# A change to a kernel

A Trainium2 kernel in Tile. Each change is traced through the code before it is run; then its result is given, and at the end why.

## The reference

~~~python
import numpy as np
import jax
import jax.numpy as jnp
def _softmax(x, axis=-1):
    return jax.nn.softmax(x, axis=axis)
def _gelu(x):
    return jax.nn.gelu(x, approximate=True)
def _silu(x):
    return jax.nn.silu(x)
def _sigmoid(x):
    return jax.nn.sigmoid(x)
def _layernorm(x, axis=-1, eps=1e-5):
    m = jnp.mean(x, axis=axis, keepdims=True)
    v = jnp.var(x, axis=axis, keepdims=True)
    return (x - m) / jnp.sqrt(v + eps)
def _scatter_add(tgt, idx, src, axis=0):
    return tgt.at[idx].add(src)
def _segment_sum(src, seg, n):
    return jax.ops.segment_sum(src, seg, n)
kernel_name = 'mk_adj_resnorm_d2_adj_512_ea45e1'
def setup_inputs(seed: int = 0):
    np.random.seed(seed)
    _w = jnp.asarray
    def _rec_inputs():
        import jax
        import jax.numpy as jnp
        _gk = jax.random.key(seed)
        x = -0.0005207 + 1.001 * jax.random.normal(jax.random.fold_in(_gk, 1), (3327, 512), jnp.float32)
        _a = jax.random.bernoulli(jax.random.fold_in(_gk, 2), 0.00120228, (3327, 3327))
        _a = jnp.logical_or(_a, jnp.swapaxes(_a, -1, -2))
        _a = jnp.logical_or(_a, jnp.eye(3327, dtype=bool))
        _af = _a.astype(jnp.float32)
        adj = _af
        return x, adj
    x, adj = _rec_inputs()
    def _L0_gnn_setup():
        import jax, jax.numpy as jnp
        import numpy as np
        N, F, H, FO = (4096, 512, 4, 128)
        NEG_INF = -10000000000.0
        LRELU_ALPHA = 0.2
        key = jax.random.key(seed)
        k_x, k_a, k_w, k_as, k_an = jax.random.split(key, 5)
        X = jax.random.normal(k_x, (N, F), dtype=jnp.float32)
        A = (jax.random.uniform(k_a, (N, N)) < 0.01).astype(jnp.float32)
        A = jnp.minimum(A + jnp.eye(N, dtype=jnp.float32), 1.0)
        W = jax.random.normal(k_w, (H, F, FO), dtype=jnp.float32) * 0.05
        b = jnp.zeros((H, FO), dtype=jnp.float32)
        a_self = jax.random.normal(k_as, (H, FO), dtype=jnp.float32) * 0.05
        a_neigh = jax.random.normal(k_an, (H, FO), dtype=jnp.float32) * 0.05
        return {'X': X, 'A': A, 'W': W, 'b': b, 'a_self': a_self, 'a_neigh': a_neigh}
    _L0_gnn_all = _L0_gnn_setup()
    _L0_gnn_in = {k: v for k, v in _L0_gnn_all.items() if k in ('W', 'b', 'a_self', 'a_neigh', )}
    del _L0_gnn_all
    def _L1_gnn_setup():
        import jax, jax.numpy as jnp
        import numpy as np
        N = 6144
        D_IN = 512
        D_OUT = 512
        DENSITY = 0.005
        key = jax.random.key(seed)
        ks = jax.random.split(key, 12)
        x = jax.random.normal(ks[0], (N, D_IN), dtype=jnp.float32)
        adj_a = (jax.random.uniform(ks[1], (N, N)) < DENSITY).astype(jnp.float32)
        adj_b = (jax.random.uniform(ks[2], (N, N)) < DENSITY).astype(jnp.float32)
        W_sa = jax.random.normal(ks[3], (D_IN, D_OUT), dtype=jnp.float32) * (1.414 / np.sqrt(D_IN + D_OUT))
        a_sa = jax.random.normal(ks[4], (1, 2 * D_OUT), dtype=jnp.float32) * (1.414 / np.sqrt(1 + 2 * D_OUT))
        stdv = 1.0 / np.sqrt(D_OUT)
        W_gcnb = jax.random.uniform(ks[5], (D_IN, D_OUT), minval=-stdv, maxval=stdv, dtype=jnp.float32)
        b_gcnb = jax.random.uniform(ks[6], (D_OUT,), minval=-stdv, maxval=stdv, dtype=jnp.float32)
        s = 1.0 / np.sqrt(2 * D_IN)
        Wa = jax.random.uniform(ks[7], (1, 2 * D_IN), minval=-s, maxval=s, dtype=jnp.float32)
        ba = jax.random.uniform(ks[8], (1,), minval=-s, maxval=s, dtype=jnp.float32)
        Wb = jax.random.uniform(ks[9], (1, 2 * D_IN), minval=-s, maxval=s, dtype=jnp.float32)
        bb = jax.random.uniform(ks[10], (1,), minval=-s, maxval=s, dtype=jnp.float32)
        return {'x': x, 'adj_a': adj_a, 'adj_b': adj_b, 'W_sa': W_sa, 'a_sa': a_sa, 'W_gcnb': W_gcnb, 'b_gcnb': b_gcnb, 'Wa': Wa, 'ba': ba, 'Wb': Wb, 'bb': bb}
    _L1_gnn_all = _L1_gnn_setup()
    _L1_gnn_in = {k: v for k, v in _L1_gnn_all.items() if k in ('W_sa', 'a_sa', 'W_gcnb', 'b_gcnb', 'Wa', 'ba', 'Wb', 'bb', )}
    del _L1_gnn_all
    return {
        "x": x,
        "adj": adj,
        "L0_gnn_W": _L0_gnn_in["W"],
        "L0_gnn_b": _L0_gnn_in["b"],
        "L0_gnn_a_self": _L0_gnn_in["a_self"],
        "L0_gnn_a_neigh": _L0_gnn_in["a_neigh"],
        "L1_gnn_W_sa": _L1_gnn_in["W_sa"],
        "L1_gnn_a_sa": _L1_gnn_in["a_sa"],
        "L1_gnn_W_gcnb": _L1_gnn_in["W_gcnb"],
        "L1_gnn_b_gcnb": _L1_gnn_in["b_gcnb"],
        "L1_gnn_Wa": _L1_gnn_in["Wa"],
        "L1_gnn_ba": _L1_gnn_in["ba"],
        "L1_gnn_Wb": _L1_gnn_in["Wb"],
        "L1_gnn_bb": _L1_gnn_in["bb"],
    }
def reference(x, adj, L0_gnn_W, L0_gnn_b, L0_gnn_a_self, L0_gnn_a_neigh, L1_gnn_W_sa, L1_gnn_a_sa, L1_gnn_W_gcnb, L1_gnn_b_gcnb, L1_gnn_Wa, L1_gnn_ba, L1_gnn_Wb, L1_gnn_bb):
    import jax
    import jax.numpy as jnp
    def _L0_gnn_ref(X, A, W, b, a_self, a_neigh):
        import jax, jax.numpy as jnp
        import numpy as np
        N, F, H, FO = (4096, 512, 4, 128)
        NEG_INF = -10000000000.0
        LRELU_ALPHA = 0.2
        feats = jnp.einsum('nf,hfo->hno', X, W)
        e_s = jnp.einsum('hno,ho->hn', feats, a_self)
        e_n = jnp.einsum('hno,ho->hn', feats, a_neigh)
        logits = e_s[:, :, None] + e_n[:, None, :]
        logits = jnp.where(logits > 0, logits, LRELU_ALPHA * logits)
        logits = logits + NEG_INF * (1.0 - A)[None, :, :]
        attn = jax.nn.softmax(logits, axis=-1)
        out = jnp.einsum('hnm,hmo->hno', attn, feats)
        out = out + b[:, None, :]
        out = jnp.transpose(out, (1, 0, 2)).reshape(X.shape[0], -1)
        return jax.nn.relu(out)
    def _L1_gnn_ref(x, adj_a, adj_b, W_sa, a_sa, W_gcnb, b_gcnb, Wa, ba, Wb, bb):
        import jax, jax.numpy as jnp
        import numpy as np
        N = 6144
        D_IN = 512
        D_OUT = 512
        DENSITY = 0.005
        type_sum_a = adj_a @ x
        type_sum_b = adj_b @ x
        attn_a = jax.nn.sigmoid(jnp.concatenate([type_sum_a, x], axis=1) @ Wa.T + ba)
        attn_b = jax.nn.sigmoid(jnp.concatenate([type_sum_b, x], axis=1) @ Wb.T + bb)
        h = x @ W_sa
        Hd = h.shape[1]
        s_left = h @ a_sa[0, :Hd]
        s_right = h @ a_sa[0, Hd:]
        scores = s_left[:, None] + s_right[None, :]
        e = jnp.where(adj_a != 0, jnp.exp(-jax.nn.leaky_relu(scores, 0.01)), 0.0)
        attn = e / (jnp.sum(e, axis=1, keepdims=True) + 1e-05)
        x_a = attn @ h
        x_b = adj_b @ (x @ W_gcnb) + b_gcnb
        return jax.nn.sigmoid(attn_a * x_a + attn_b * x_b)
    x = _layernorm(x + _L0_gnn_ref(x, adj, L0_gnn_W, L0_gnn_b, L0_gnn_a_self, L0_gnn_a_neigh), axis=-1)
    x = _layernorm(x + _L1_gnn_ref(x, adj, adj, L1_gnn_W_sa, L1_gnn_a_sa, L1_gnn_W_gcnb, L1_gnn_b_gcnb, L1_gnn_Wa, L1_gnn_ba, L1_gnn_Wb, L1_gnn_bb), axis=-1)
    return x
~~~

## The kernel

This version passes the check below. Parts that the changes do not touch are left out, as marked.

~~~python
from contextlib import ExitStack
import concourse.bass as bass
import concourse.tile as tile
from concourse import mybir
from concourse.masks import make_identity
from concourse._compat import with_exitstack
F32 = mybir.dt.float32
AF = mybir.ActivationFunctionType
ALU = mybir.AluOpType
AX = mybir.AxisListType
# ... lines 11 to 18 stand in the diff
    cut = rows - rows % 16
    if cut:
# ... lines 21 to 28 stand in the diff
    xT: bass.AP,
    adj: bass.AP,
    adjT: bass.AP,
    W0: bass.AP,
    b0: bass.AP,
    a_self: bass.AP,
    a_neigh: bass.AP,
    W_sa: bass.AP,
    a_sa: bass.AP,
    W_g: bass.AP,
    b_g: bass.AP,
    Wa: bass.AP,
    ba: bass.AP,
    Wb: bass.AP,
    bb: bass.AP,
    out: bass.AP,
):
    nc = tc.nc
    N, F = x.shape
    H, _, FO = W0.shape
    KT = F // P
    NT = (N + P - 1) // P
    NFULL = N // P
    def rows(t):
        return min(P, N - t * P)
    def load_adjT(dst, t0, g, n0, nw):
        if rows(t0 + g - 1) == P:
            nc.sync.dma_start(
                dst[:, :g, :nw],
                adjT[t0 * P : (t0 + g) * P, n0 : n0 + nw].rearrange("(t p) n -> p t n", p=P),
            )
        else:
            assert g == 1
            load_rows(nc, dst[:, 0, :nw], adjT[t0 * P : N, n0 : n0 + nw], N - t0 * P)
    def groups(g):
        full = [(t, min(g, NFULL - t)) for t in range(0, NFULL, g)]
        return full + ([(NFULL, 1)] if NFULL < NT else [])
    const = ctx.enter_context(tc.tile_pool(name="const", bufs=1))
    ident = const.tile([P, P], F32, name="ident")
    make_identity(nc, ident)
    ones = const.tile([P, 32], F32, name="ones")
# ... lines 70 to 74 left out
    bias0 = const.tile([P, F], F32, name="bias0")
    nc.sync.dma_start(bias0, row_bcast(b0, F))
    bias_g = const.tile([P, F], F32, name="bias_g")
# ... lines 78 to 85 left out
    x1_pool = ctx.enter_context(tc.tile_pool(name="x1", bufs=1))
    x1 = x1_pool.tile([P, NT, F], F32, name="x1")
    def transpose_bcast(dst, col, nr):
        nc.tensor.transpose(dst, col.to_broadcast([nr, P]), ident[:nr, :nr])
    def normalise(pool, t0, tiles, stats):
        nt = len(tiles)
# ... lines 92 to 106 left out
    with tc.tile_pool(name="feats", bufs=1) as feats_pool:
        feats = feats_pool.tile([P, NT, F], F32, name="feats")
        with tc.tile_pool(name="p0", bufs=1) as p0, tc.tile_pool(name="p0s", bufs=2) as p0s, tc.tile_pool(
            name="p0ps", bufs=2, space=PSUM
        ) as ps0:
            w0 = p0.tile([P, KT, H, FO], F32, name="w0")
# ... lines 113 to 115 left out
            for s, a in enumerate((a_self, a_neigh)):
                a_row = p0s.tile([P, F], F32, tag="a_row", name=f"a_row{s}")
                nc.sync.dma_start(a_row, row_bcast(a, F))
                for k in range(KT):
                    prod = p0s.tile([P, H, FO], F32, tag="prod", name=f"prod{s}_{k}")
# ... lines 121 to 123 left out
            CH = 2 * P
            for c0 in range(0, N, CH):
                cw = min(CH, N - c0)
                xc = p0s.tile([P, KT, CH], F32, tag="xc", name=f"xc{c0}")
# ... lines 128 to 131 left out
                    pf = ps0.tile([P, F], F32, tag="pf", name=f"pf{t}")
# ... lines 133 to 140 left out
                    pr = ps0.tile([P, H, P], F32, tag="pr", name=f"pr{t}")
# ... lines 142 to 145 left out
            mx = p0.tile([P, NT, H, NC3], F32, name="mx")
            nc.vector.memset(mx, 0.0)
            MC = (N + NC3 - 1) // NC3
# ... lines 149 to 170 left out
        NB, G = 512, 4
        with tc.tile_pool(name="m0", bufs=2) as m0p, tc.tile_pool(name="m0o", bufs=1, space=PSUM) as pso, tc.tile_pool(
# ... lines 173 to 177 left out
                rr = m0p.tile([P, 2, H, NB], F32, tag="rr", name=f"rr{n0}")
# ... lines 179 to 181 left out
                        pt = pst.tile([P, H, P], F32, tag="pt", name=f"prr{t}_{s}")
# ... lines 183 to 219 left out
                sT = m0p.tile([P, NB], F32, tag="sT", name=f"sT{n0}", bufs=1)
# ... lines 221 to 223 left out
                stats = m0p.tile([P, 4, 2], F32, tag="stats", name=f"stats{n0}")
# ... lines 225 to 228 left out
                    pt = pst.tile([P, H, P], F32, tag="pt", name=f"po_t{t}")
# ... lines 230 to 241 left out
                    st6 = m0p.tile([P, 6], F32, tag="st6", name=f"st6_{t}")
# ... lines 243 to 245 left out
    hg = ctx.enter_context(tc.tile_pool(name="hg", bufs=1))
    hf = hg.tile([P, NT, F], F32, name="hf")
    gf = hg.tile([P, NT, F], F32, name="gf")
    NCOL = 6
    pc = hg.tile([P, NT, NCOL], F32, name="pc")
# ... lines 251 to 253 left out
    with tc.tile_pool(name="p1", bufs=1) as p1, tc.tile_pool(name="p1s", bufs=2) as p1s, tc.tile_pool(
        name="p1ps", bufs=2, space=PSUM
    ) as ps1:
        wsa = p1.tile([P, KT, F], F32, name="wsa")
        nc.sync.dma_start(wsa, W_sa.rearrange("(k p) o -> p k o", p=P))
        wg = p1.tile([P, KT, F], F32, name="wg")
        nc.sync.dma_start(wg, W_g.rearrange("(k p) o -> p k o", p=P))
        v1 = p1.tile([P, KT, NCOL], F32, name="v1")
        for s in range(2):
            a_row = p1s.tile([P, F], F32, tag="a_row", name=f"asa_row{s}")
            nc.sync.dma_start(a_row, row_bcast(a_sa, F, s * F))
            for k in range(KT):
                prod = p1s.tile([P, F], F32, tag="prod", name=f"sprod{s}_{k}")
                nc.vector.tensor_mul(prod, wsa[:, k], a_row)
                nc.vector.tensor_reduce(v1[:, k, s : s + 1], prod, AX.X, ALU.add)
        with nc.allow_non_contiguous_dma(reason="four vectors of 512, onto partitions"):
            for i, w in enumerate((Wa, Wb)):
                for s in range(2):
                    src = w[0:1, s * F : (s + 1) * F].rearrange("o (k p) -> p (o k)", p=P)
                    nc.sync.dma_start(v1[:, :, 2 + 2 * s + i], src)
        for t in range(NT):
            r = rows(t)
            pt = ps1.tile([P, KT, P], F32, tag="pt", name=f"x1t{t}")
            for k in range(KT):
                nc.tensor.transpose(pt[:, k, :r], x1[:r, t, k * P : (k + 1) * P], ident[:r, :r])
            xt1 = p1s.tile([P, KT, P], F32, tag="xt1", name=f"xt1_{t}")
            nc.scalar.copy(xt1[:, :, :r], pt[:, :, :r])
            pcol = ps1.tile([P, NCOL], F32, tag="pcol", name=f"pcol{t}")
            ph = ps1.tile([P, F], F32, tag="ph", name=f"ph{t}")
            pg = ps1.tile([P, F], F32, tag="pg", name=f"pg{t}")
            for k in range(KT):
                first, last = k == 0, k == KT - 1
# ... lines 286 to 295 left out
    NJ, G = 3, 4
    NB = NJ * P
    with tc.tile_pool(name="m1", bufs=2) as m1p, tc.tile_pool(name="m1o", bufs=1, space=PSUM) as pso, tc.tile_pool(
        name="m1t", bufs=2, space=PSUM
    ) as pst:
        for n0 in range(0, N, NB):
# ... lines 302 to 304 left out
            for j, t in enumerate(tiles):
                r = rows(t)
                pt = pst.tile([P, 2, P], F32, tag="pt", name=f"psr{t}")
# ... lines 308 to 310 left out
            acc = m1p.tile([P, 3, NB], F32, tag="acc", name=f"acc{n0}", bufs=1)
            nc.gpsimd.memset(acc, 0.0)
            pa = [pso.tile([P, F], F32, tag=f"pa{j}", name=f"pa{j}_{n0}") for j in range(len(tiles))]
            pb = [pso.tile([P, F], F32, tag=f"pb{j}", name=f"pb{j}_{n0}") for j in range(len(tiles))]
            for t0, g in groups(G):
                at = m1p.tile([P, G, NB], F32, tag="at", name=f"at{n0}_{t0}")
                load_adjT(at, t0, g, n0, nw)
                for t in range(t0, t0 + g):
# ... lines 319 to 327 left out
                    nc.scalar.activation(ev, ev, AF.Exp)
                    first, last = t == 0, t == NT - 1
                    for j, tn in enumerate(tiles):
                        c = slice(j * P, j * P + rows(tn))
                        nc.tensor.matmul(pa[j][: rows(tn)], e[:r, c], hf[:r, t, :], start=first, stop=last)
                        nc.tensor.matmul(
                            pb[j][: rows(tn)], at[:r, t - t0, c], gf[:r, t, :], start=first, stop=last
                        )
                    nc.vector.tensor_add(acc[:r, 0, :nw], acc[:r, 0, :nw], ev)
                    for i in range(2):
                        nc.vector.scalar_tensor_tensor(
                            acc[:r, 1 + i, :nw], a, pc[:r, t, 2 + i : 3 + i], acc[:r, 1 + i, :nw], ALU.mult, ALU.add
                        )
            stats = m1p.tile([P, 4, 2], F32, tag="stats", name=f"stats1_{n0}")
            for j, t in enumerate(tiles):
                r = rows(t)
                pd = pst.tile([P, 3], F32, tag="pt", name=f"pd1_{t}")
                for i in range(3):
                    nc.tensor.matmul(
                        pd[:r, i : i + 1], acc[:, i, j * P : j * P + r], ones[:, 0:1], start=True, stop=True
                    )
                gate = m1p.tile([P, 4], F32, tag="gate", name=f"gate{t}")
                for i in range(2):
                    nc.scalar.activation(
                        gate[:r, i : i + 1], pd[:r, 1 + i : 2 + i], AF.Sigmoid, bias=gbias[:r, t, i : i + 1]
                    )
                nc.vector.tensor_scalar_add(gate[:r, 2:3], pd[:r, 0:1], 1e-5)
                nc.vector.reciprocal(gate[:r, 2:3], gate[:r, 2:3])
                nc.vector.tensor_mul(gate[:r, 3:4], gate[:r, 0:1], gate[:r, 2:3])
                za = m1p.tile([P, F], F32, tag="za", name=f"za{t}")
                zb = m1p.tile([P, F], F32, tag="zb", name=f"zb{t}")
                nc.scalar.activation(za[:r], pa[j][:r], AF.Copy, scale=gate[:r, 3:4])
                nc.vector.tensor_add(zb[:r], pb[j][:r], bias_g[:r])
                nc.vector.scalar_tensor_tensor(za[:r], zb[:r], gate[:r, 1:2], za[:r], ALU.mult, ALU.add)
                nc.scalar.activation(za[:r], za[:r], AF.Sigmoid)
                y = x1[:r, t, :]
                nc.vector.tensor_add(y, y, za[:r])
                st6 = m1p.tile([P, 6], F32, tag="st6", name=f"st6b_{t}")
                nc.vector.bn_stats(st6[:r], y)
                nc.vector.bn_aggr(stats[:r, j, :], st6[:r])
            normalise(m1p, f"b{n0}", tiles, stats)
# ... lines 369 to 374 stand in the diff
    "adj": "adj",
    "adjT": "adj",
    "W0": "L0_gnn_W",
    "b0": "L0_gnn_b",
    "a_self": "L0_gnn_a_self",
    "a_neigh": "L0_gnn_a_neigh",
    "W_sa": "L1_gnn_W_sa",
    "a_sa": "L1_gnn_a_sa",
    "W_g": "L1_gnn_W_gcnb",
    "b_g": "L1_gnn_b_gcnb",
    "Wa": "L1_gnn_Wa",
    "ba": "L1_gnn_ba",
# ... lines 387 to 392 stand in the diff
    from concourse.bass_utils import run_bass_kernel_spmd
    nc = bacc.Bacc("TRN2", target_bir_lowering=False, num_devices=1)
# ... lines 395 to 401 stand in the diff
    out = nc.dram_tensor("out_0", shape, F32, kind="ExternalOutput").ap()
    with tile.TileContext(nc) as tc:
        gat_then_gated_gnn(tc, *args.values(), out)
    return run_bass_kernel_spmd(nc, [arrays], core_ids=[0]).results[0]["out_0"]
~~~

## The check

Each version is built for the chip and then run in the instruction-level simulator with its race detector on. The run must end, and the outputs must be finite and agree with the reference within bounds. A version can fail by a data race, a semaphore race, a deadlock, NaN or inf, wrong values, a read of memory that it has not written, or a refusal by the build. The simulator fills memory that was never written with NaN and refuses most reads of bytes that still belong to an earlier tile. Tile gives a tile its slot at its first write; tiles of one tag take their slots in the order in which the code first writes them, while other ready work may be reordered; a deadlock over slots is found when the kernel is built.

## Change 1, to the kernel above

~~~diff
--- before.py
+++ after.py
@@ -11,8 +11,21 @@
 PSUM = bass.MemoryType.PSUM
 P = 128
 LN_EPS = 1e-5
+I32 = mybir.dt.int32
 BIG = 1e30
 NEG = 1e10
+NG = (12, 14)
+S = 24
+CAPS = (23, 14, 12, 11, 10, 10, 9, 9, 8, 7, 7, 6) + (23, 14, 12, 12, 11, 10, 10, 9, 9, 8, 8, 7, 6, 5)
+LW = 32
+ND = 25
+LEVELS = 4
+U = 6
+GB = 7
+AT = 10
+PIECES = 3
+NCOL = 6
+GRP = 4
 def row_bcast(src, n, offset=0):
     return bass.AP(tensor=src.tensor, offset=src.offset + offset, ap=[[0, P], [1, n]])
 def load_rows(nc, dst, src, rows):
@@ -21,8 +34,656 @@
         nc.sync.dma_start(dst[:cut], src[:cut])
     if cut < rows:
         nc.sync.dma_start(dst[cut:rows], src[cut:rows])
+def top8(nc, pool, dst, src, width, tag, i):
+    for r in range(S // 8):
+        nc.vector.max(dst[:, 8 * r : 8 * r + 8], src)
+        if 8 * (r + 1) < S:
+            rest = pool.tile([P, width], F32, tag=f"top{tag}", name=f"top{tag}{i}_{r}", bufs=2)
+            nc.vector.match_replace(rest, dst[:, 8 * r : 8 * r + 8], src, 0.0)
+            src = rest
 @with_exitstack
-def gat_then_gated_gnn(
+def sparse_pass(
+    ctx: ExitStack,
+    tc: tile.TileContext,
+    flag: bass.AP,
+    x: bass.AP,
+    xT: bass.AP,
+    adjT: bass.AP,
+    W0: bass.AP,
+    b0: bass.AP,
+    a_self: bass.AP,
+    a_neigh: bass.AP,
+    W_sa: bass.AP,
+    a_sa: bass.AP,
+    W_g: bass.AP,
+    b_g: bass.AP,
+    Wa: bass.AP,
+    ba: bass.AP,
+    Wb: bass.AP,
+    bb: bass.AP,
+    out: bass.AP,
+):
+    nc = tc.nc
+    N, F = out.shape
+    NP = x.shape[0]
+    H, _, FO = W0.shape
+    KT = F // P
+    NT = NP // P
+    assert len(CAPS) == NT == sum(NG) and NP == N + 1
+    HC = F // 2 + H
+    ROW = F + 2 * H
+    CH = 512
+    chunks = list(range(0, NP, CH))
+    T0 = (0, NG[0])
+    ctx.enter_context(tc.manual_schedule())
+    const = ctx.enter_context(tc.tile_pool(name="const", bufs=1))
+    dram = ctx.enter_context(tc.tile_pool(name="dram", bufs=1, space=bass.MemoryType.DRAM))
+    table0 = dram.tile([NP, ROW], F32, name="table0")
+    table1 = dram.tile([NP, ROW], F32, name="table1")
+    lists = [dram.tile([n * P, LW], I32, name=f"lists{i}") for i, n in enumerate(NG)]
+    def scatter(group, dst, rows, src, last=None):
+        put = nc.gpsimd.indirect_dma_start(
+            out=dst, out_offset=bass.IndirectOffsetOnAxis(ap=rows, axis=0), in_=src, in_offset=None,
+            bounds_check=last, oob_is_err=last is None,
+        ).ins
+        tc.declare_no_dep(put, group=group, reason="their rows are disjoint")
+        tc.add_to_no_dep_group(group, put)
+        nc.gpsimd.nop(nofuse=True)
+    x1a = ctx.enter_context(tc.tile_pool(name="x1a", bufs=1))
+    x1 = [x1a.tile([P, NG[0], ROW], F32, name="x1a"), None]
+    srt = [const.tile([P, n, LW], I32, name=f"srt{i}") for i, n in enumerate(NG)]
+    ident = const.tile([P, P], F32, name="ident")
+    ones = const.tile([P, P], F32, name="ones")
+    bias0 = const.tile([P, F], F32, name="bias0")
+    bias_g = const.tile([P, F], F32, name="bias_g")
+    bias6 = const.tile([P, NCOL], F32, name="bias6")
+    v1 = const.tile([P, KT, NCOL], F32, name="v1")
+    def place(j):
+        return (0, j) if j < NG[0] else (1, j - NG[0])
+    def own(j):
+        g, i = place(j)
+        return srt[g][:, i, S : S + 1]
+    def row1(j):
+        g, i = place(j)
+        return x1[g][:, i, :]
+    p0 = tc.alloc_tile_pool(name="p0", bufs=1, side="right")
+    psl = tc.alloc_tile_pool(name="psl", bufs=1, space=PSUM, side="right")
+    pj = tc.alloc_tile_pool(name="pj", bufs=1, side="left")
+    psf = tc.alloc_tile_pool(name="psf", bufs=2, space=PSUM, side="left")
+    w0 = pj.tile([P, KT, 2, HC], F32, name="w0")
+    for h in range(H):
+        nc.sync.dma_start(
+            w0[:, :, h // 2, (h % 2) * FO : (h % 2 + 1) * FO], W0[h].rearrange("(k p) o -> p k o", p=P)
+        )
+    a_rows = []
+    for s, a in enumerate((a_neigh, a_self)):
+        a_row = pj.tile([P, F], F32, name=f"a_row{s}")
+        nc.scalar.dma_start(a_row, row_bcast(a, F))
+        a_rows.append(a_row)
+    xcs = {}
+    def load_x(i):
+        if i < len(chunks):
+            c0 = chunks[i]
+            cw = min(CH, NP - c0)
+            xc = xcs[i] = pj.tile([P, KT, CH], F32, tag="xc", name=f"xc{c0}", bufs=3)
+            nc.scalar.dma_start(xc[:, :, :cw], xT[:, c0 : c0 + cw].rearrange("(k p) n -> p k n", p=P))
+    load_x(0)
+    load_x(1)
+    wsa0 = pj.tile([P, KT, F], F32, name="wsa0")
+    nc.scalar.dma_start(wsa0, W_sa.rearrange("(k p) o -> p k o", p=P))
+    asa_rows = []
+    for s in range(2):
+        a_row = pj.tile([P, F], F32, name=f"asa_row{s}")
+        nc.scalar.dma_start(a_row, row_bcast(a_sa, F, s * F))
+        asa_rows.append(a_row)
+    load_x(2)
+    with nc.allow_non_contiguous_dma(reason="four vectors of 512, onto partitions"):
+        for i, w in enumerate((Wa, Wb)):
+            for s in range(2):
+                src = w[0:1, s * F : (s + 1) * F].rearrange("o (k p) -> p (o k)", p=P)
+                nc.scalar.dma_start(v1[:, :, 3 * s + 1 + i], src)
+    nc.scalar.dma_start(bias0, row_bcast(b0, F))
+    nc.scalar.dma_start(bias_g, row_bcast(b_g, F))
+    nc.gpsimd.memset(bias6, 0.0)
+    nc.scalar.dma_start(bias6[:, 4:5], row_bcast(ba, 1))
+    nc.scalar.dma_start(bias6[:, 5:6], row_bcast(bb, 1))
+    halves = []
+    for m0, m1 in ((0, 16), (16, NT)):
+        ms = [m0 + 4 * c + s for s in range(4) for c in range(4) if m0 + 4 * c + s < m1]
+        halves.append(ms)
+    pairs_of = []
+    for ms in halves:
+        left = list(ms)
+        while left:
+            a = left.pop(0)
+            b = left.pop(0) if left and left[0] > a else None
+            pairs_of.append((a, b))
+    loaded = {}
+    def load_adj(i):
+        c0 = chunks[i]
+        cw = min(CH, NP - c0)
+        rows = adjT.rearrange("(t p) n -> p t n", p=P)
+        for a, b in pairs_of:
+            at = p0.tile([P, 2, CH], F32, tag="at", name=f"at{c0}_{a}", bufs=AT)
+            if b is None:
+                nc.sync.dma_start(at[:, 0, :cw], rows[:, a, c0 : c0 + cw])
+            else:
+                nc.sync.dma_start(at[:, :, :cw], rows[:, a : b + 1 : b - a, c0 : c0 + cw])
+                loaded[i, b] = at[:, 1, :cw]
+            loaded[i, a] = at[:, 0, :cw]
+    for i in range(len(chunks)):
+        load_adj(i)
+    nc.vector.memset(ones, 1.0)
+    make_identity(nc, ident)
+    pow2 = p0.tile([P, 4, 32], F32, name="pow2")
+    nc.gpsimd.memset(pow2, 0.0)
+    pq = p0.tile([P, 8], I32, name="pq")
+    nc.gpsimd.iota(pq, pattern=[[-16, 8]], base=0, channel_multiplier=1)
+    inside = p0.tile([P, 8], F32, name="inside")
+    nc.vector.tensor_scalar(inside, pq, 0, None, ALU.is_ge)
+    upto = p0.tile([P, 8], F32, name="upto")
+    nc.vector.tensor_scalar(upto, pq, 15, None, ALU.is_le)
+    nc.vector.tensor_mul(inside, inside, upto)
+    nc.vector.tensor_scalar(inside, inside, 256.0, None, ALU.mult)
+    nc.vector.tensor_scalar(pq, pq, 127, None, ALU.add)
+    nc.vector.tensor_scalar(pq, pq, 23, None, ALU.logical_shift_left)
+    for s in range(4):
+        nc.vector.tensor_mul(pow2[:, s, 8 * s : 8 * s + 8], inside, pq.bitcast(F32))
+    blk = p0.tile([P, 2], F32, name="blk")
+    nc.gpsimd.iota(
+        blk, pattern=[[P, 2]], base=0, channel_multiplier=1, allow_small_or_imprecise_dtypes=True
+    )
+    NM = max(NG)
+    degs = p0.tile([P, ND, NM], F32, name="degs")
+    nc.gpsimd.iota(
+        degs, pattern=[[-1, ND], [0, NM]], base=ND - 1, channel_multiplier=0,
+        allow_small_or_imprecise_dtypes=True,
+    )
+    before = p0.tile([P, P], F32, name="before")
+    nc.gpsimd.memset(before, 1.0)
+    nc.gpsimd.affine_select(
+        before, before, pattern=[[1, P]], compare_op=ALU.is_gt, fill=0.0, base=0, channel_multiplier=-1
+    )
+    all1 = p0.tile([P, ND * NM], F32, name="all1")
+    nc.gpsimd.memset(all1, 1.0)
+    st = p0.tile([P, NT, LW], I32, name="st")
+    nc.gpsimd.memset(st, 0)
+    nc.gpsimd.iota(st[:, :, S], pattern=[[P, NT]], base=0, channel_multiplier=1)
+    zrow = p0.tile([1, ROW], F32, name="zrow")
+    nc.gpsimd.memset(zrow, 0.0)
+    nc.gpsimd.memset(zrow[:, F : F + 1], BIG)
+    nc.gpsimd.dma_start(table1[N:NP, :], zrow)
+    nrow = p0.tile([1, ROW], F32, name="nrow")
+    nc.gpsimd.memset(nrow, 0.0)
+    nc.gpsimd.memset(nrow[:, F : F + H], -BIG)
+    over = p0.tile([P, NT, S], F32, name="over")
+    nc.gpsimd.memset(over, 0.0)
+    for j, c in enumerate(CAPS):
+        nc.gpsimd.memset(over[:, j, c:S], 1.0)
+    nc.gpsimd.memset(x1[0][:, :, F + NCOL : ROW], 0.0)
+    for s in range(2):
+        for hh in range(2):
+            prod = pj.tile([P, KT, 2, FO], F32, tag="prod", name=f"prod{s}_{hh}", bufs=2)
+            nc.vector.tensor_mul(
+                prod,
+                w0[:, :, hh, 0 : 2 * FO].rearrange("p k (h o) -> p k h o", h=2),
+                a_rows[s][:, hh * 2 * FO : (hh + 1) * 2 * FO]
+                .rearrange("p (k h o) -> p k h o", k=1, h=2)
+                .to_broadcast([P, KT, 2, FO]),
+            )
+            nc.vector.tensor_reduce(w0[:, :, s, 2 * FO + 2 * hh : 2 * FO + 2 * hh + 2], prod, AX.X, ALU.add)
+    for s in range(2):
+        for k in range(KT):
+            prod = pj.tile([P, F], F32, tag="prod1", name=f"sprod{s}_{k}", bufs=2)
+            nc.gpsimd.tensor_mul(prod, wsa0[:, k], asa_rows[s])
+            nc.vector.tensor_reduce(v1[:, k, 3 - 3 * s : 4 - 3 * s], prod, AX.X, ALU.add)
+    lst = p0.tile([P, NT, S], F32, name="lst")
+    ovf = p0.tile([P, NT, 3], F32, name="ovf")
+    deg = [p0.tile([P, n], F32, name=f"deg{i}") for i, n in enumerate(NG)]
+    valid = p0.tile([P, NT, S], F32, name="valid")
+    def features(t):
+        i = t * P // CH
+        xc = xcs[i]
+        o = t * P - chunks[i]
+        pf = psf.tile([P, 2, 512], F32, tag="pf", name=f"pf{t}")
+        for k in range(KT):
+            for hh in range(2):
+                nc.tensor.matmul(
+                    pf[:, hh, :HC], xc[:, k, o : o + P], w0[:, k, hh, :], start=(k == 0), stop=(k == KT - 1)
+                )
+        row = pj.tile([P, ROW], F32, tag="row", name=f"row{t}", bufs=4)
+        nc.scalar.copy(row[:, 0:F].rearrange("p (h o) -> p h o", h=2), pf[:, :, 0 : F // 2])
+        nc.scalar.copy(row[:, F:ROW].rearrange("p (h o) -> p h o", h=2), pf[:, :, F // 2 : HC])
+        nc.scalar.copy(st[:, t, S + 1 : S + 1 + H].bitcast(F32), pf[:, 1, F // 2 : HC])
+        if (t + 1) * P % CH == 0:
+            load_x(i + 3)
+        nc.gpsimd.dma_start(table0[t * P : (t + 1) * P, :], row)
+        if t == NT - 1:
+            nc.gpsimd.dma_start(table0[N:NP, F : F + H], nrow[:, F : F + H])
+    def list_pieces(i):
+        c0 = chunks[i]
+        cw = min(CH, NP - c0)
+        nt = cw // P
+        t0 = c0 // P
+        g, l0 = place(t0)
+        pc = psl.tile([P, 2, CH], F32, tag="pc", name=f"pc{c0}")
+        v = p0.tile([P, 2, CH], F32, tag="v", name=f"v{c0}", bufs=2)
+        for half, ms in enumerate(halves):
+            for m in ms:
+                c, s = (m - 16 * half) // 4, (m - 16 * half) % 4
+                nc.tensor.matmul(
+                    pc[32 * c : 32 * c + 32, half, :cw], pow2[:, s, :], loaded[i, m],
+                    start=(s == 0), stop=(m + 1 not in ms or s == 3),
+                )
+            rows = 32 * ((len(ms) + 3) // 4)
+            nc.scalar.activation(
+                v[:rows, half, :cw], pc[:rows, half, :cw], AF.Identity, bias=blk[:rows, half : half + 1]
+            )
+        widths = [32 * ((len(ms) + 3) // 4) for ms in halves]
+        yield
+        ent = p0.tile([P, 4, S], F32, tag="ent", name=f"ent{c0}", bufs=2)
+        for j in range(nt):
+            pv = psl.tile([P, 2 * P], F32, tag="pv", name=f"pv{t0 + j}", bufs=2)
+            for half, w in enumerate(widths):
+                nc.tensor.transpose(
+                    pv[:, half * P : half * P + w], v[:w, half, j * P : (j + 1) * P], ident[:w, :w]
+                )
+            top8(nc, p0, ent[:, j, :], pv[:, : P + widths[1]], P + widths[1], "v", t0 + j)
+            if j < nt - 1:
+                yield
+        ei = p0.tile([P, 4, S], I32, tag="ei", name=f"ei{c0}")
+        nc.vector.tensor_copy(ei[:, :nt], ent[:, :nt])
+        nb = p0.tile([P, 4, S], I32, tag="nb", name=f"nb{c0}")
+        nc.vector.tensor_scalar(nb[:, :nt], ei[:, :nt], 255, 4, ALU.bitwise_and, ALU.logical_shift_left)
+        nc.vector.tensor_scalar(ei[:, :nt], ei[:, :nt], 8, None, ALU.logical_shift_right)
+        code = p0.tile([P, 4, S], F32, tag="code", name=f"code{c0}")
+        nc.vector.tensor_copy(code[:, :nt], ei[:, :nt])
+        nbf = p0.tile([P, 4, S], F32, tag="nbf", name=f"nbf{c0}")
+        nc.vector.tensor_scalar(nbf[:, :nt], nb[:, :nt], -126, None, ALU.add)
+        cand = p0.tile([P, 4, LEVELS, S], F32, tag="cand", name=f"cand{c0}")
+        bits = p0.tile([P, 4, S], I32, tag="bits", name=f"bits{c0}")
+        for lv in range(LEVELS):
+            nc.vector.tensor_scalar(bits[:, :nt], code[:, :nt].bitcast(I32), 23, None, ALU.logical_shift_right)
+            nc.vector.tensor_add(cand[:, :nt, lv, :], nbf[:, :nt], bits[:, :nt])
+            nc.vector.scalar_tensor_tensor(
+                cand[:, :nt, lv, :], code[:, :nt], 0.0, cand[:, :nt, lv, :], ALU.is_gt, ALU.mult
+            )
+            nc.vector.tensor_scalar(bits[:, :nt], code[:, :nt].bitcast(I32), 0x7F800000, None, ALU.bitwise_and)
+            nc.vector.tensor_sub(code[:, :nt], code[:, :nt], bits[:, :nt].bitcast(F32))
+        nc.vector.tensor_reduce(ovf[:, t0 : t0 + nt, 0], code[:, :nt], AX.X, ALU.max)
+        nc.vector.tensor_scalar(ovf[:, t0 : t0 + nt, 1], ent[:, :nt, S - 1], -255.0, None, ALU.add)
+        yield
+        for j in range(nt):
+            top8(nc, p0, lst[:, t0 + j, :], cand[:, j].rearrange("p l s -> p (l s)"), LEVELS * S, "c", t0 + j)
+        nc.vector.tensor_copy(ovf[:, t0 : t0 + nt, 2], lst[:, t0 : t0 + nt, S - 1])
+        some = p0.tile([P, 4, S], F32, tag="some", name=f"some{c0}")
+        nc.vector.tensor_scalar(some[:, :nt], lst[:, t0 : t0 + nt], 0.0, None, ALU.is_gt)
+        nc.vector.tensor_reduce(deg[g][:, l0 : l0 + nt], some[:, :nt], AX.X, ALU.add)
+        nc.vector.tensor_scalar(some[:, :nt], some[:, :nt], float(-(N + 1)), float(N), ALU.mult, ALU.add)
+        nc.vector.tensor_add(st[:, t0 : t0 + nt, 0:S], some[:, :nt], lst[:, t0 : t0 + nt])
+        yield
+    def rank(g):
+        n = NG[g]
+        w = ND * n
+        oh = p0.tile([P, ND, NM], F32, tag="oh", name=f"oh{g}")[:, :, :n]
+        nc.vector.tensor_tensor(
+            oh, degs[:, :, :n], deg[g].rearrange("p (o t) -> p o t", o=1).to_broadcast([P, ND, n]), ALU.is_equal
+        )
+        ohc = p0.tile([P, ND * NM], F32, tag="ohc", name=f"ohc{g}")[:, :w]
+        nc.vector.tensor_copy(ohc.rearrange("p (v t) -> p v t", v=ND), oh)
+        pr = psl.tile([P, 2, CH], F32, tag="pc", name=f"pr{g}")
+        nc.tensor.matmul(pr[:, 0, :w], ones, ohc, start=True, stop=True)
+        nc.tensor.matmul(pr[:, 1, :w], before, ohc, start=True, stop=True)
+        tots = p0.tile([P, ND * NM], F32, tag="tots", name=f"tots{g}")[:, :w]
+        nc.vector.tensor_copy(tots, pr[:, 0, :w])
+        cum = p0.tile([P, ND * NM], F32, tag="cum", name=f"cum{g}")[:, :w]
+        nc.vector.tensor_tensor_scan(cum, all1[:, :w], tots, 0.0, ALU.mult, ALU.add)
+        nc.vector.tensor_sub(cum, cum, tots)
+        nc.vector.tensor_add(cum, cum, pr[:, 1, :w])
+        nc.vector.tensor_mul(cum, cum, ohc)
+        rk = p0.tile([P, NM], F32, tag="rk", name=f"rk{g}")
+        nc.vector.tensor_reduce(rk[:, :n], cum.rearrange("p (v t) -> p t v", v=ND), AX.X, ALU.add)
+        ranki = p0.tile([P, NM], I32, tag="ranki", name=f"ranki{g}", bufs=2)
+        nc.vector.tensor_copy(ranki[:, :n], rk[:, :n])
+        return ranki
+    def sort(g, ranki, queue):
+        for t in range(NG[g]):
+            scatter(f"lists{g}", lists[g][:, :], ranki[:, t : t + 1], st[:, T0[g] + t, :])
+        queue.dma_start(srt[g], lists[g].rearrange("(t p) w -> p t w", p=P))
+    def covered():
+        for g, n in enumerate(NG):
+            nc.vector.tensor_scalar(valid[:, T0[g] : T0[g] + n, :], srt[g][:, :, 0:S], N, None, ALU.is_lt)
+        bad = p0.tile([P, 4], F32, name="bad")
+        nc.vector.tensor_reduce(bad[:, 0:1], ovf, AX.XY, ALU.max)
+        nc.vector.tensor_scalar(bad[:, 0:1], bad[:, 0:1], 0.0, None, ALU.is_gt)
+        nc.vector.tensor_mul(over, over, valid)
+        nc.vector.tensor_reduce(bad[:, 1:2], over, AX.XY, ALU.max)
+        nc.vector.tensor_reduce(bad[:, 2:3], valid[:, :, 0], AX.X, ALU.add)
+        nc.vector.tensor_scalar(bad[:, 2:3], bad[:, 2:3], -1.0, float(NT), ALU.mult, ALU.add)
+        nc.vector.tensor_reduce(bad[:, 3:4], bad[:, 0:3], AX.X, ALU.add)
+        pb = psl.tile([P, 2, CH], F32, tag="pc", name="pbad")
+        nc.tensor.matmul(pb[:, 0, 0:1], ones, bad[:, 3:4], start=True, stop=True)
+        nc.vector.tensor_scalar(flag, pb[0:1, 0, 0:1], -1.0, None, ALU.add)
+    ts = iter(range(NT))
+    def more(n):
+        for _ in range(n):
+            t = next(ts, None)
+            if t is not None:
+                features(t)
+    NC0 = NG[0] * P // CH
+    assert NG[0] * P % CH == 0
+    more(5)
+    for i in range(NC0):
+        for step, _ in enumerate(list_pieces(i)):
+            more((2, 1, 1, 1, 0, 0)[step])
+    ranki = rank(0)
+    sort(0, ranki, nc.gpsimd)
+    more(NT)
+    def later_lists():
+        for i in range(NC0, len(chunks)):
+            yield from list_pieces(i)
+        ranki = rank(1)
+        yield
+        sort(1, ranki, nc.sync)
+        yield
+        covered()
+        yield
+    psf.release()
+    pj.release()
+    gp = ctx.enter_context(tc.tile_pool(name="gp", bufs=1))
+    m0 = ctx.enter_context(tc.tile_pool(name="m0", bufs=2))
+    ps = ctx.enter_context(tc.tile_pool(name="ps", bufs=1, space=PSUM))
+    def gather(table, j):
+        n = (CAPS[j] + U - 1) // U
+        w = (CAPS[j] + n - 1) // n
+        g, i = place(j)
+        got = []
+        for s0 in range(0, CAPS[j], w):
+            m = min(w, CAPS[j] - s0)
+            buf = gp.tile([P, U, ROW], F32, tag="g", name=f"g_{nc.next_id()}", bufs=GB)
+            for s in range(s0, s0 + m):
+                nc.gpsimd.indirect_dma_start(
+                    out=buf[:, s - s0, :], out_offset=None, in_=table[:, :],
+                    in_offset=bass.IndirectOffsetOnAxis(ap=srt[g][:, i, s : s + 1], axis=0),
+                )
+            got.append((s0, m, buf))
+        return got
+    def stats(pool, y, mv):
+        st6 = pool.tile([P, 6], F32, tag="st6", name=f"st6_{nc.next_id()}")
+        nc.vector.bn_stats(st6, y)
+        nc.vector.bn_aggr(mv, st6)
+    def rsqrt(pool, mv, n, tag):
+        v = pool.tile([P, GRP], F32, tag="rv", name=f"rv{tag}")[:, :n]
+        r = pool.tile([P, GRP], F32, tag="rr", name=f"rr{tag}")[:, :n]
+        t = pool.tile([P, GRP], F32, tag="rt", name=f"rt{tag}")[:, :n]
+        d = pool.tile([P, GRP], F32, tag="rd", name=f"rd{tag}")[:, :n]
+        nc.vector.tensor_scalar(v, mv[:, :n, 1], LN_EPS, None, ALU.add)
+        nc.vector.tensor_scalar(t.bitcast(I32), v.bitcast(I32), 1, None, ALU.logical_shift_right)
+        nc.vector.tensor_scalar(r.bitcast(I32), t.bitcast(I32), -1.0, float(0x5F3759DF), ALU.mult, ALU.add)
+        for _ in range(3):
+            nc.vector.tensor_mul(t, r, r)
+            nc.vector.scalar_tensor_tensor(t, t, -0.5, v, ALU.mult, ALU.mult)
+            nc.vector.scalar_tensor_tensor(r, t, 1.5, r, ALU.add, ALU.mult)
+        nc.vector.scalar_tensor_tensor(d, mv[:, :n, 0], -1.0, r, ALU.mult, ALU.mult)
+        return r, d
+    class Norm:
+        def __init__(self, pool, tag, ends):
+            self.pool, self.tag, self.ends = pool, tag, ends
+            self.first, self.mv = 0, None
+        def add(self, k, y):
+            if self.mv is None:
+                self.mv = self.pool.tile([P, GRP, 2], F32, tag="mv", name=f"mv{self.tag}{k}")
+            stats(self.pool, y, self.mv[:, k - self.first, :])
+            if k not in self.ends:
+                return None
+            n = k - self.first + 1
+            done = (self.first, *rsqrt(self.pool, self.mv, n, f"{self.tag}{k}"))
+            self.first, self.mv = k + 1, None
+            return done
+    first = list(range(NG[0]))
+    order0 = first[-2:][::-1] + first[:-2] + list(range(NG[0], NT))
+    got, ws, accs = {}, {}, {}
+    def own_x(j):
+        nc.gpsimd.indirect_dma_start(
+            out=row1(j)[:, 0:F], out_offset=None, in_=x, in_offset=bass.IndirectOffsetOnAxis(ap=own(j), axis=0)
+        )
+    def weigh_a(j):
+        c = CAPS[j]
+        g, i = place(j)
+        w = ws[j] = m0.tile([P, S, H], F32, tag="w", name=f"w{j}", bufs=3)
+        es = srt[g][:, i : i + 1, S + 1 : S + 1 + H].bitcast(F32)
+        for s0, n, buf in got[j]:
+            nc.vector.tensor_add(w[:, s0 : s0 + n, :], buf[:, :n, F : F + H], es.to_broadcast([P, n, H]))
+        nc.vector.scalar_tensor_tensor(w[:, :c], w[:, :c], 0.2, w[:, :c], ALU.mult, ALU.max)
+        mx = m0.tile([P, 1, H], F32, tag="mx", name=f"mx{j}")
+        nc.vector.tensor_reduce(mx[:, 0, :], w[:, :c].rearrange("p s h -> p h s"), AX.X, ALU.max)
+        nc.vector.tensor_sub(w[:, :c], w[:, :c], mx.to_broadcast([P, c, H]))
+        nc.scalar.activation(w[:, :c], w[:, :c], AF.Exp)
+    def weigh_b(j):
+        c, w = CAPS[j], ws[j]
+        den = m0.tile([P, 1, H], F32, tag="den", name=f"den{j}")
+        nc.vector.tensor_reduce(den[:, 0, :], w[:, :c].rearrange("p s h -> p h s"), AX.X, ALU.add)
+        nc.vector.reciprocal(den, den)
+        nc.vector.tensor_mul(w[:, :c], w[:, :c], den.to_broadcast([P, c, H]))
+    def attend(j):
+        w = ws[j]
+        acc = accs[j] = ps.tile([P, F], F32, tag="acc", name=f"acc{j}", bufs=2)
+        nc.tensor.matmul(acc, ident, bias0, start=True, stop=False)
+        for s0, n, buf in got[j]:
+            for s in range(s0, s0 + n):
+                gv = buf[:, s - s0, 0:F].rearrange("p (h o) -> p h o", h=H)
+                if s % 3 == 2:
+                    for h in range(H):
+                        nc.scalar.activation(gv[:, h, :], gv[:, h, :], AF.Copy, scale=w[:, s, h : h + 1])
+                else:
+                    nc.vector.tensor_tensor(
+                        gv, gv, w[:, s, :].rearrange("p (h o) -> p h o", o=1).to_broadcast([P, H, FO]), ALU.mult
+                    )
+                nc.tensor.matmul(acc, ident, buf[:, s - s0, 0:F], start=False, stop=(s == CAPS[j] - 1))
+    turned = {}
+    def publish1(j, scale, shift):
+        nc.scalar.activation(row1(j)[:, 0:F], row1(j)[:, 0:F], AF.Identity, scale=scale, bias=shift)
+        pt = turned[j] = ps.tile([P, KT, P], F32, tag="pt", name=f"x1t{j}")
+        for k in range(KT):
+            nc.tensor.transpose(pt[:, k, :], row1(j)[:, k * P : (k + 1) * P], ident)
+    def publish2(j):
+        xt1 = m0.tile([P, KT, P], F32, tag="xt1", name=f"xt1_{j}")
+        nc.scalar.copy(xt1, turned[j])
+        pcol = turned[j] = ps.tile([P, NCOL], F32, tag="pcol", name=f"pcol{j}")
+        for k in range(KT):
+            nc.tensor.matmul(pcol, xt1[:, k, :], v1[:, k, :], start=(k == 0), stop=(k == KT - 1))
+    def publish3(j):
+        nc.vector.tensor_add(row1(j)[:, F : F + NCOL], turned[j], bias6)
+    def publish4(j):
+        scatter("table1", table1[:, :], own(j), row1(j), N - 1)
+    for j in order0[: NG[0]]:
+        own_x(j)
+    lag = later_lists()
+    norm = Norm(m0, "n0", {3, 7, 11, 15, 19, 22, 24, 25})
+    AHEAD = 2
+    for i in range(AHEAD):
+        got[order0[i]] = gather(table0, order0[i])
+    weigh_a(order0[0])
+    weigh_b(order0[0])
+    todo = [[], [], [], []]
+    i = 0
+    x1b = None
+    lists_left = sum(2 + 3 + min(4, (NP - c) // P) - 1 - 1 for c in chunks[NC0:]) + 3
+    while i < NT or i == NT or any(todo):
+        if x1b is None and i + AHEAD >= NG[0]:
+            for _ in lag:
+                pass
+            psl.release()
+            p0.release()
+            x1b = ctx.enter_context(tc.tile_pool(name="x1b", bufs=1, side="right"))
+            x1[1] = x1b.tile([P, NG[1], ROW], F32, name="x1b")
+            nc.vector.memset(x1[1][:, :, F + NCOL : ROW], 0.0)
+        if i + AHEAD < NT:
+            j = order0[i + AHEAD]
+            if j >= NG[0]:
+                own_x(j)
+            got[j] = gather(table0, j)
+        for j in todo[3]:
+            publish4(j)
+        todo[3] = []
+        for j in todo[2]:
+            publish3(j)
+        todo[3], todo[2] = todo[2], []
+        for j in todo[1][:1]:
+            publish2(j)
+        todo[2], todo[1] = todo[1][:1], todo[1][1:]
+        for j, scale, shift in todo[0][:1]:
+            publish1(j, scale, shift)
+            todo[1].append(j)
+        todo[0] = todo[0][1:]
+        if i < NT:
+            attend(order0[i])
+        if 0 < i <= NT:
+            j = order0[i - 1]
+            y = row1(j)[:, 0:F]
+            nc.vector.scalar_tensor_tensor(y, accs[j], 0.0, y, ALU.max, ALU.add)
+            done = norm.add(i - 1, y)
+            if done:
+                k0, scale, shift = done
+                todo[0] += [
+                    (order0[k], scale[:, k - k0 : k - k0 + 1], shift[:, k - k0 : k - k0 + 1]) for k in range(k0, i)
+                ]
+        if i + 1 < NT:
+            weigh_a(order0[i + 1])
+        for _ in range(PIECES):
+            next(lag, None)
+        if i + 1 < NT:
+            weigh_b(order0[i + 1])
+        i += 1
+    w1 = ctx.enter_context(tc.tile_pool(name="w1", bufs=1, side="right"))
+    m1 = ctx.enter_context(tc.tile_pool(name="m1", bufs=2))
+    ps1 = ctx.enter_context(tc.tile_pool(name="ps1", bufs=1, space=PSUM, side="right"))
+    wsa = w1.tile([P, KT, F], F32, name="wsa")
+    nc.sync.dma_start(wsa, W_sa.rearrange("(k p) o -> p k o", p=P))
+    wg = w1.tile([P, KT, F], F32, name="wg")
+    nc.sync.dma_start(wg, W_g.rearrange("(k p) o -> p k o", p=P))
+    by_len = sorted(range(NT), key=lambda j: CAPS[j])
+    mid = by_len[4:]
+    order = by_len[:2]
+    while mid:
+        order.append(mid.pop())
+        if mid:
+            order.append(mid.pop(0))
+    order += by_len[2:4][::-1]
+    ew, gates, sums, plain, proj, zs = {}, {}, {}, {}, {}, {}
+    def weights_a(j):
+        c = CAPS[j]
+        e = ew[j] = m1.tile([P, S], F32, tag="e", name=f"e{j}", bufs=3)
+        gate = gates[j] = m1.tile([P, 12], F32, tag="gate", name=f"gate{j}", bufs=5)
+        for s0, n, g in got[j]:
+            nc.vector.tensor_scalar(e[:, s0 : s0 + n], g[:, :n, F], row1(j)[:, F + 3 : F + 4], None, ALU.add)
+        nc.vector.scalar_tensor_tensor(e[:, :c], e[:, :c], 0.01, e[:, :c], ALU.mult, ALU.max)
+        nc.scalar.activation(e[:, :c], e[:, :c], AF.Exp, scale=-1.0, accum_out=gate[:, 2:3])
+        for i, (s0, n, g) in enumerate(got[j]):
+            nc.vector.tensor_reduce(
+                gate[:, 4 + 2 * i : 6 + 2 * i], g[:, :n, F + 1 : F + 3].rearrange("p s i -> p i s"), AX.X, ALU.add
+            )
+        nc.vector.tensor_add(gate[:, 0:2], gate[:, 4:6], row1(j)[:, F + 4 : F + 6])
+        for i in range(1, len(got[j])):
+            nc.vector.tensor_add(gate[:, 0:2], gate[:, 0:2], gate[:, 4 + 2 * i : 6 + 2 * i])
+        nc.scalar.activation(gate[:, 0:2], gate[:, 0:2], AF.Tanh, scale=0.5)
+    def weights_b(j):
+        c, e, gate = CAPS[j], ew[j], gates[j]
+        nc.vector.tensor_scalar(gate[:, 2:3], gate[:, 2:3], 1e-5, None, ALU.add)
+        nc.vector.tensor_scalar(gate[:, 0:2], gate[:, 0:2], 0.5, 0.5, ALU.mult, ALU.add)
+        nc.vector.reciprocal(gate[:, 2:3], gate[:, 2:3])
+        nc.vector.tensor_scalar(e[:, :c], e[:, :c], gate[:, 2:3], gate[:, 0:1], ALU.mult, ALU.mult)
+    def pairs(n):
+        return (3 * n) // 8
+    def weighted(j):
+        e = ew[j]
+        sw = sums[j] = m1.tile([P, F], F32, tag="sw", name=f"sw{j}")
+        for s0, n, g in got[j]:
+            for i in range(n):
+                s = s0 + i
+                if s == 0:
+                    nc.vector.tensor_scalar(sw, g[:, 0, 0:F], e[:, 0:1], None, ALU.mult)
+                else:
+                    nc.vector.scalar_tensor_tensor(sw, g[:, i, 0:F], e[:, s : s + 1], sw, ALU.mult, ALU.add)
+                if i < 2 * pairs(n) and i % 2:
+                    nc.vector.tensor_add(g[:, i, 0:F], g[:, i - 1, 0:F], g[:, i, 0:F])
+    def plain_rows(j, paired):
+        rows = []
+        for s0, n, g in got[j]:
+            k = 2 * pairs(n)
+            rows += [g[:, i, 0:F] for i in (range(1, k, 2) if paired else range(k, n))]
+        return rows
+    def plain_sum(j, paired):
+        if not paired:
+            plain[j] = ps.tile([P, F], F32, tag="acc", name=f"acc1_{j}", bufs=2)
+        rows = plain_rows(j, paired)
+        last = paired or not plain_rows(j, True)
+        for i, row in enumerate(rows):
+            nc.tensor.matmul(
+                plain[j], ident, row, start=(not paired and i == 0), stop=(last and i == len(rows) - 1)
+            )
+    def turn(j, half):
+        src = sums[j] if half == 0 else zs[j, "sp"]
+        pt = (ps, ps1)[half].tile([P, KT, P], F32, tag="pt", name=f"pt{half}_{j}")
+        for k in range(KT):
+            nc.tensor.transpose(pt[:, k, :], src[:, k * P : (k + 1) * P], ident)
+        sT = zs[j, half] = m1.tile([P, KT, P], F32, tag=f"sT{half}", name=f"sT{half}_{j}")
+        nc.scalar.copy(sT, pt)
+    def project(j, half):
+        sT, wt = zs[j, half], (wsa, wg)[half]
+        if half == 0:
+            proj[j] = ps1.tile([P, F], F32, tag="po", name=f"po{j}", bufs=2)
+        for k in range(KT):
+            nc.tensor.matmul(proj[j], sT[:, k, :], wt[:, k, :], start=(half + k == 0), stop=(half + k == KT))
+    norm = Norm(m1, "n1", {3, 7, 11, 15, 19, 22, 24, 25})
+    at_ = lambda i: order[i] if 0 <= i < NT else None
+    for i in range(3):
+        got[at_(i)] = gather(table1, at_(i))
+    weights_a(at_(0))
+    weights_b(at_(0))
+    for i in range(NT + 2):
+        j, j1, jp, jpp = at_(i), at_(i + 1), at_(i - 1), at_(i - 2)
+        if at_(i + 3) is not None:
+            got[at_(i + 3)] = gather(table1, at_(i + 3))
+        if jp is not None:
+            sp = zs[jp, "sp"] = m1.tile([P, F], F32, tag="sp", name=f"sp{jp}")
+            nc.scalar.activation(sp, plain[jp], AF.Copy, scale=gates[jp][:, 1:2])
+        if jpp is not None:
+            za = zs[jpp] = m1.tile([P, F], F32, tag="za", name=f"za{jpp}", bufs=GRP + 2)
+            nc.vector.scalar_tensor_tensor(za, bias_g, gates[jpp][:, 1:2], proj[jpp], ALU.mult, ALU.add)
+            nc.scalar.activation(za, za, AF.Tanh, scale=0.5)
+        if jp is not None:
+            turn(jp, 0)
+        if j is not None:
+            plain_sum(j, False)
+            weighted(j)
+        if jp is not None:
+            project(jp, 0)
+            turn(jp, 1)
+        if j is not None:
+            plain_sum(j, True)
+        if jp is not None:
+            project(jp, 1)
+        if j1 is not None:
+            weights_a(j1)
+        done = None
+        if jpp is not None:
+            za = zs[jpp]
+            nc.vector.scalar_tensor_tensor(za, za, 0.5, row1(jpp)[:, 0:F], ALU.mult, ALU.add)
+        if j1 is not None:
+            weights_b(j1)
+        if jpp is not None:
+            done = norm.add(i - 2, zs[jpp])
+        if done:
+            k0, scale, shift = done
+            for k in range(k0, i - 1):
+                z = zs[order[k]]
+                nc.scalar.activation(
+                    z, z, AF.Identity, scale=scale[:, k - k0 : k - k0 + 1], bias=shift[:, k - k0 : k - k0 + 1]
+                )
+                scatter("out", out, own(order[k]), z, N - 1)
+@with_exitstack
+def dense_pass(
     ctx: ExitStack,
     tc: tile.TileContext,
     x: bass.AP,
@@ -369,6 +1030,13 @@
             for t in tiles:
                 r = rows(t)
                 nc.gpsimd.dma_start(out[t * P : t * P + r, :], x1[:r, t, :])
+def gat_then_gated_gnn(tc, x, xT, adj, adjT, W0, b0, a_self, a_neigh, *rest):
+    N = adj.shape[0]
+    with tc.tile_pool(name="flag", bufs=1) as pool:
+        flag = pool.tile([1, 1], I32, name="flag")
+        sparse_pass(tc, flag, x, xT, adjT, W0, b0, a_self, a_neigh, *rest)
+        with tc.If(tc.nc.values_load(flag[0:1, 0:1]) > 0):
+            dense_pass(tc, x[:N], xT[:, :N], adj, adjT[:N, :N], W0, b0, a_self, a_neigh, *rest)
 _INS = {
     "x": "x",
     "xT": "x",
@@ -387,6 +1055,7 @@
     "Wb": "L1_gnn_Wb",
     "bb": "L1_gnn_bb",
 }
+_PADDED = {"x": (0,), "xT": (1,), "adjT": (0, 1)}
 def kernel(**inputs):
     import numpy as np
     import concourse.bacc as bacc
@@ -395,7 +1064,10 @@
     arrays, args = {}, {}
     for name, source in _INS.items():
         a = np.asarray(inputs[source])
-        a = np.ascontiguousarray(a.T if name in ("xT", "adjT") else a)
+        a = a.T if name in ("xT", "adjT") else a
+        if name in _PADDED:
+            a = np.pad(a, [(0, -n % P if d in _PADDED[name] else 0) for d, n in enumerate(a.shape)])
+        a = np.ascontiguousarray(a)
         arrays[f"in_{name}"] = a
         args[name] = nc.dram_tensor(f"in_{name}", a.shape, mybir.dt.from_np(a.dtype), kind="ExternalInput").ap()
     shape = np.asarray(inputs["x"]).shape
~~~

### Trace

1. Hunks in order.
 - Constants: `NG`, `CAPS`, `AT`, `GB` and others.
 - `top8`, plus a new `sparse_pass` with DRAM tiles `table0`, `table1`, `lists0/1`, PSUM pools `psl`, `psf`, `ps`, `ps1`, rings `at`, `xc`, `g`, `za`, and gathers and scatters on gpsimd.
 - The old kernel becomes `dense_pass`.
 - A wrapper adds `flag` and `tc.If`.
 - `_PADDED` pads x, xT and adjT from 3327 to 3328.

2. Shapes. NP = 3328 = 26*128, N+1 = NP, `len(CAPS)` = 12+14 = 26, so the assert holds. There are seven chunks of 512, the last of 256. `NC0` = 1536/512 = 3, and the remainder assert holds.

3. PSUM. `psl` has `pc` (4 KiB, two banks) and `pv` x2, which is 4 banks. `psf` has `pf` 2x2 = 4, for 8 in all. After `psf.release()`, `ps` takes acc 2 + pt 1 + pcol 1 = 4, again 8. After `psl.release()`, `ps1` takes pt 1 + po 2. It fits.

4. SBUF at the widest point (`p0` with `gp`).
 - const: 3328+512+512+2048+2048+24+96 = 8568. x1a: 12*2080 = 24960.
 - p0: at 40960, v 8192, rank scratch 5600, `over`/`lst`/`valid` 7488, st 3328, zrow and nrow 4160, degs/before/all1 3312, the rest 8384: 81424.
 - gp: 7*6*2080 = 87360. m0: about 5550.
 - The sum is about 207,870 bytes against about 208 KiB, as the Trainium skill's SBUF page gives. Padding some sixty tiles to 32 bytes adds under 2 KiB. The earlier phase with pj (69,888) is smaller, and the last phase is about 201 KB. It fits.

5. Does the list encoding stay exact? `pow2` holds 256*2^(p-16b) for p-16b in 0..15. The shifted exponents lie in 15..254, so every masked product is finite times 0. A sum stays below 2^24 including the block id. The id `blk` = 32c+8s+b+128*half equals 8m+b, so the source is 16*id+bit. Candidates are 16*id-126+127+bit = node+1, and `some*(-(N+1))+N+lst` gives node, or N when empty. Exact.

6. Accumulation in `pc`: four quadrants of one bank are open together, each with start at s==0. The Trainium skill's PSUM page makes groups in different quadrants independent. In half 1, c=2 has m=24,25 only; 26 is not in `ms`, so stop is set at 25. The s=0 matmul writes all 32 partitions, so rows 64..95 are defined. `v[:96]` and `pv[:, :224]` read only written bytes.

7. Are ranks a permutation, leaving no row of `lists` unwritten? Degrees run 0..24 and `degs` runs 24..0. The exclusive scan plus the strict `before` matmul counts each node once, so all 1536 or 1792 rows are written. The pad node has degree 0 and is last. Columns 24..31 of `st` come from the memset, the iota and `features`; tiles 0..11 have their features before `sort(0)` (5+15 = 20 done) and the rest before `sort(1)`. Closed.

8. Flag: the pad row is the one row with no first neighbour, so the total of `bad` is 1 and minus 1 gives 0. A degree above a cap, or a full list, makes it positive and the dense version runs. Bad caps therefore cost time, not correctness.

9. NaN on padding? table0 row N has zero features and logits overwritten by -BIG. In a real row exp gives 0, since the self loop gives the maximum at least one real logit. In the pad row all weights equal 1 before division, times zero features. Its variance plus 1e-5 is positive. In layer 1 `zrow` gives BIG, so exp(-BIG) = 0 and the denominator is 1e-5. The pad scatter index N exceeds `N - 1` and is dropped. Finite.

10. Algebra of layer 1. `v1` column 0 is right, 3 left, 1-2 neighbour gates, 4-5 own gates; the reads of F, F+3, F+1:F+3 and F+4:F+6 agree. `0.5*tanh(0.5z)` lacks a constant 0.5, which layer norm removes. Projection after summing is linear, and `stop=(half + k == KT)` is true only at half 1, k 3. `gate` needs 4+2*3+2 = 12 columns for cap 23; it has 12. In `weighted`, row i is overwritten only after `sw` has used it, and unpaired rows are untouched.

11. Ring `at`: each chunk writes 14 tiles into 10 slots, all loads traced ahead on sync. Readers go through pairs (0,4),(8,12),(1,5) in load order, so slots free in order. The sync work behind the loads in `sparse_pass` is `sort(1, ..., nc.sync)` and the loads of `wsa` and `wg`, needed only after those matmuls. No cycle.

12. Ring `g`, 7 slots. Layer 0 starts with tiles 11, 10, 0: 1+2+4 = 7. Gathering tile 1 (3 slots) before `attend(10)` waits for tiles 11 and 10. Their readers are on PE, DVE and ACT and need no later gpsimd work. Could the lag's `covered`, on DVE between attends, need a scatter behind a gather that waits on a later attend? Neighbouring tiles need at most 4+3 = 7, so the gather of i+2 needs only attends up to i, already ahead on DVE. The lag has 22+3 = 25 yields and ends at i=8, before group 1 is needed at i=10.

13. Layer 1 order begins 1,1,4,2,4 slots. The gather of the fifth tile waits for the third tile's sums at i=2; its own weights come at i=3, with 2+4 = 6 live. `za` has 6 slots; the first group scatters at i=5 behind a gather freed by i=6, and the slot is next needed at i=8. Closed.

14. The `rr` ring of two in `Norm`: the last group's rsqrt (i=26) waits for `publish1` of index 22 at i=27. That ACT operation follows `publish2` of 21, whose transposes need only work ahead of the rsqrt; the PE `pcol` that waits on DVE comes after. No cycle if each engine keeps its own written order. How `manual_schedule` treats a slot freed by a later line is left open here; `load_adj` already relies on it from its eleventh tile on.

15. Races: `scatter` drops ordering only among rows of one permutation. The `zrow` write goes to row N, which no table1 scatter reaches. Reads of `lists`, `table0` and `table1` are outside the groups, so Tile's tracking applies.

16. Operands: no gpsimd instruction touches PSUM, each DVE operation has at most one PSUM input, and tables are fp32 on both sides. The dense body follows the sparse pools' exit and adds only `flag`.

17. No fault was established. The riskiest new accesses are the `g` gathers issued ahead of the releases they need; the 4+3 = 7 count against `GB = 7` closes them. Remaining doubt lies in `manual_schedule`, the no-dep scatters and the narrow space. A pass is expected.

Verdict before the run: it passes the check (chance of passing: 77 in 100).

### Result

The version passed the check.

## Why change 1 passed

A near version produced NaN or inf:

~~~text
NonfiniteError: pq_327 has 1 nonfinite elements, 0.09765625%
~~~

From that version to this one:

~~~diff
--- before.py
+++ after.py
@@ -185,5 +185,6 @@
     nc.vector.tensor_scalar(upto, pq, 15, None, ALU.is_le)
     nc.vector.tensor_mul(inside, inside, upto)
-    nc.vector.tensor_scalar(pq, pq, 127 + 8, None, ALU.add)
+    nc.vector.tensor_scalar(inside, inside, 256.0, None, ALU.mult)
+    nc.vector.tensor_scalar(pq, pq, 127, None, ALU.add)
     nc.vector.tensor_scalar(pq, pq, 23, None, ALU.logical_shift_left)
     for s in range(4):
~~~

The place most easily broken is the construction of `pow2`, which turns integers into float powers of two by placing them in the exponent field. `pq` holds p-16b over 128 partitions and 8 columns, from -112 to 127. With `nc.vector.tensor_scalar(pq, pq, 127, None, ALU.add)` the shifted fields run from 15 to 254, so every `pq.bitcast(F32)` is a finite normal number. Multiplying by `inside` then zeroes the unwanted columns safely. The factor 256 comes from `nc.vector.tensor_scalar(inside, inside, 256.0, None, ALU.mult)`.

The near version folded that factor into the bias, `127 + 8`. Its fields run from 23 to 262. Field 255 with a zero mantissa is infinity, and p-16b = 120 occurs only at p = 120, b = 0. That is one of 1024 elements, or 0.09765625%, which is the message's count for `pq_327`. The values above 255 spill into the sign bit and stay finite, so they are not counted. That element is masked: `inside` is 0 there, and infinity times 0 would put NaN into `pow2` had the run gone on (not run).

The deciding rule is the fp32 encoding together with the code's ranges; the message confirms it, and no skill page is needed.

On a chip. No chip run of this version is shown, and a pass in the simulator leaves that open.

The trace in hindsight. The forecast was right. Step 5 decided it: "the shifted exponents lie in 15..254, so every masked product is finite times 0", which is exactly what the near version lost. Recounted and holding: 207,864 bytes in step 4 against "about 207,870", 14 tiles per chunk in step 11, 25 yields in step 12 and 1,1,4,2,4 slots in step 13. Step 14 left the treatment of `manual_schedule` open; the pass settles, for this build and simulator, that no slot cycle arises, and step 17's doubt about space and the no-dep scatters likewise. Step 17 named the `g` ring as riskiest, whereas the near version broke in the lines of step 5.

To carry over. Where a change builds floats by adding a bias and shifting into the exponent field, compute the field's smallest and largest value over every element, masked ones included: a field of 255 gives infinity, and a zero mask turns it into NaN.
